# Gate diagonals for the final combine built inside the Pool scatter loop, and the dispatch scatters of the pipelined phase spread out

A Trainium2 kernel in raw Bass, reviewed for correctness before it was run.

## The reference

~~~python
import numpy as np
import jax
import jax.numpy as jnp
def _softmax(x, axis=-1):
    return jax.nn.softmax(x, axis=axis)
def _gelu(x):
    return jax.nn.gelu(x, approximate=True)
def _silu(x):
    return jax.nn.silu(x)
def _sigmoid(x):
    return jax.nn.sigmoid(x)
def _layernorm(x, axis=-1, eps=1e-05):
    m = jnp.mean(x, axis=axis, keepdims=True)
    v = jnp.var(x, axis=axis, keepdims=True)
    return (x - m) / jnp.sqrt(v + eps)
def _scatter_add(tgt, idx, src, axis=0):
    return tgt.at[idx].add(src)
def _segment_sum(src, seg, n):
    return jax.ops.segment_sum(src, seg, n)
kernel_name = 'mk_flamingo_gated_d1_seqx_r8_33b8e8'
def setup_inputs(seed: int=0):
    np.random.seed(seed)
    _w = jnp.asarray
    def _rec_inputs():
        import jax
        import jax.numpy as jnp
        _rk = jax.random.key(seed)
        x = 0.0002417 + 0.9998 * jax.random.normal(jax.random.fold_in(_rk, 1), (32, 128, 128), jnp.float32)
        _lenS = 128 - jax.random.randint(jax.random.fold_in(_rk, 7), (32,), 0, max(1, 128 // 4) + 1, jnp.int32)
        _lenS2 = 128 - jax.random.randint(jax.random.fold_in(_rk, 8), (32,), 0, max(1, 128 // 4) + 1, jnp.int32)
        _ctx_1024P = jax.random.normal(jax.random.fold_in(_rk, 11), (32, 16, 128), jnp.float32)
        _ctx_1024c = jax.random.dirichlet(jax.random.fold_in(_rk, 511), 0.3 * jnp.ones((16,), jnp.float32), (32, 128))
        _ctx_1024t = jnp.einsum('bsk,bkd->bsd', _ctx_1024c, _ctx_1024P)
        _ctx_1024t = _ctx_1024t * jax.lax.rsqrt(jnp.mean(jnp.square(_ctx_1024t)) + 1e-12) * 0.953939
        ctx_1024 = 7.22013e-05 + 1.00017 * (_ctx_1024t + 0.3 * jax.random.normal(jax.random.fold_in(_rk, 611), (32, 128, 128), jnp.float32))
        _g = jax.random.normal(jax.random.fold_in(_rk, 9001), (2, 1), jnp.float32)
        _g = jnp.sign(_g) * jnp.maximum(jnp.abs(_g), 1.0) + (_g == 0) * 1.0
        g_xattn = _g[0]
        g_ffn = _g[1]
        return (x, ctx_1024, g_xattn, g_ffn)
    x, ctx_1024, g_xattn, g_ffn = _rec_inputs()
    def _L0_xattn_setup():
        import jax, jax.numpy as jnp
        import numpy as np
        EMBED_SIZE = 128
        HEADS = 16
        HEAD_DIM = EMBED_SIZE // HEADS
        key = jax.random.key(seed)
        k1, k2, k3, k4 = jax.random.split(key, 4)
        N, L = (4, 256)
        return {'values': jax.random.normal(k1, (N, L, EMBED_SIZE), dtype=jnp.float32), 'keys': jax.random.normal(k2, (N, L, EMBED_SIZE), dtype=jnp.float32), 'query': jax.random.normal(k3, (N, L, EMBED_SIZE), dtype=jnp.float32), 'w_out': jax.random.normal(k4, (EMBED_SIZE, EMBED_SIZE), dtype=jnp.float32) * (1.0 / np.sqrt(EMBED_SIZE)), 'b_out': jnp.zeros((EMBED_SIZE,), dtype=jnp.float32)}
    _L0_xattn_all = _L0_xattn_setup()
    _L0_xattn_in = {k: v for k, v in _L0_xattn_all.items() if k in ('w_out', 'b_out')}
    del _L0_xattn_all
    def _L0_ffn_setup():
        import jax, jax.numpy as jnp
        import numpy as np
        B, S, D, F, E, K = (2, 256, 128, 512, 8, 2)
        key = jax.random.key(seed)
        ks = jax.random.split(key, 5)
        x = jax.random.normal(ks[0], (B, S, D), dtype=jnp.float32)
        Wg = jax.random.normal(ks[1], (D, E), dtype=jnp.float32) * 0.02
        W1 = jax.random.normal(ks[2], (E, D, F), dtype=jnp.float32) * 0.02
        b1 = jnp.zeros((E, F), dtype=jnp.float32)
        W2 = jax.random.normal(ks[3], (E, F, D), dtype=jnp.float32) * 0.02
        b2 = jnp.zeros((E, D), dtype=jnp.float32)
        return {'x': x, 'Wg': Wg, 'W1': W1, 'b1': b1, 'W2': W2, 'b2': b2}
    _L0_ffn_all = _L0_ffn_setup()
    _L0_ffn_in = {k: v for k, v in _L0_ffn_all.items() if k in ('Wg', 'W1', 'b1', 'W2', 'b2')}
    del _L0_ffn_all
    return {'x': x, 'ctx_1024': ctx_1024, 'g_xattn': g_xattn, 'g_ffn': g_ffn, 'L0_xattn_w_out': _L0_xattn_in['w_out'], 'L0_xattn_b_out': _L0_xattn_in['b_out'], 'L0_ffn_Wg': _L0_ffn_in['Wg'], 'L0_ffn_W1': _L0_ffn_in['W1'], 'L0_ffn_b1': _L0_ffn_in['b1'], 'L0_ffn_W2': _L0_ffn_in['W2'], 'L0_ffn_b2': _L0_ffn_in['b2']}
def reference(x, ctx_1024, g_xattn, g_ffn, L0_xattn_w_out, L0_xattn_b_out, L0_ffn_Wg, L0_ffn_W1, L0_ffn_b1, L0_ffn_W2, L0_ffn_b2):
    import jax
    import jax.numpy as jnp
    def _L0_xattn_ref(values, keys, query, w_out, b_out):
        import jax, jax.numpy as jnp
        import numpy as np
        EMBED_SIZE = 128
        HEADS = 16
        HEAD_DIM = EMBED_SIZE // HEADS
        N, q_len, _ = query.shape
        v_len = values.shape[1]
        k_len = keys.shape[1]
        v = values.reshape(N, v_len, HEADS, HEAD_DIM)
        k = keys.reshape(N, k_len, HEADS, HEAD_DIM)
        q = query.reshape(N, q_len, HEADS, HEAD_DIM)
        energy = jnp.einsum('nqhd,nkhd->nhqk', q, k)
        attn = jax.nn.softmax(energy / jnp.sqrt(jnp.float32(EMBED_SIZE)), axis=3)
        out = jnp.einsum('nhql,nlhd->nqhd', attn, v).reshape(N, q_len, EMBED_SIZE)
        return out @ w_out.T + b_out
    def _L0_ffn_ref(x, Wg, W1, b1, W2, b2):
        import jax, jax.numpy as jnp
        import numpy as np
        B, S, D, F, E, K = (2, 256, 128, 512, 8, 2)
        b, s, d = x.shape
        e = Wg.shape[1]
        T = b * s
        C = 2 * K * T // e
        xt = x.reshape(T, d)
        logits = xt.astype(jnp.float32) @ Wg.astype(jnp.float32)
        gates = jax.nn.softmax(logits, axis=-1)
        idx1 = jnp.argmax(gates, axis=-1)
        mask1 = jax.nn.one_hot(idx1, e, dtype=gates.dtype)
        gate1 = jnp.sum(gates * mask1, axis=-1)
        logits2 = jnp.where(mask1 > 0, -jnp.inf, logits)
        idx2 = jnp.argmax(logits2, axis=-1)
        mask2 = jax.nn.one_hot(idx2, e, dtype=gates.dtype)
        gate2 = jnp.sum(gates * mask2, axis=-1)
        denom = gate1 + gate2 + 1e-09
        w1 = gate1 / denom
        w2 = gate2 / denom
        p1 = jnp.cumsum(mask1, axis=0) - mask1
        pos1 = jnp.sum(p1 * mask1, axis=-1).astype(jnp.int32)
        off = jnp.sum(mask1, axis=0)
        p2 = jnp.cumsum(mask2, axis=0) - mask2 + off[None, :]
        pos2 = jnp.sum(p2 * mask2, axis=-1).astype(jnp.int32)
        keep1 = (pos1 < C).astype(xt.dtype)
        keep2 = (pos2 < C).astype(xt.dtype)
        pos1 = jnp.clip(pos1, 0, C - 1)
        pos2 = jnp.clip(pos2, 0, C - 1)
        xe = jnp.zeros((e, C, d), dtype=xt.dtype)
        xe = xe.at[idx1, pos1].add(xt * keep1[:, None])
        xe = xe.at[idx2, pos2].add(xt * keep2[:, None])
        h = jax.nn.gelu(jnp.einsum('ecd,edf->ecf', xe, W1) + b1[:, None, :], approximate=False)
        ye = jnp.einsum('ecf,efd->ecd', h, W2) + b2[:, None, :]
        out = ye[idx1, pos1] * (w1 * keep1)[:, None] + ye[idx2, pos2] * (w2 * keep2)[:, None]
        return out.reshape(b, s, d)
    x = x + jnp.tanh(g_xattn[0]) * _L0_xattn_ref(ctx_1024, ctx_1024, _layernorm(x, axis=-1), L0_xattn_w_out, L0_xattn_b_out)
    x = x + jnp.tanh(g_ffn[0]) * _L0_ffn_ref(_layernorm(x, axis=-1), L0_ffn_Wg, L0_ffn_W1, L0_ffn_b1, L0_ffn_W2, L0_ffn_b2)
    return x
_drawn_inputs = setup_inputs
def setup_inputs(seed=0):
    import zlib
    import numpy as np
    out = dict(_drawn_inputs(seed))
    spreads = {'L0_xattn_b_out': (0.0, 0.1), 'L0_ffn_b1': (0.0, 0.542), 'L0_ffn_b2': (0.0, 0.1)}
    factors = {}
    for name, (base, spread) in spreads.items():
        noise = np.random.default_rng([zlib.crc32(name.encode()), seed]).standard_normal(out[name].shape)
        drawn = base * np.exp(spread * noise) if base else spread * noise
        out[name] = jnp.asarray(drawn.astype(out[name].dtype))
    for name, factor in factors.items():
        out[name] = (out[name] * factor).astype(out[name].dtype)
    return out
~~~

## The kernel before

This version passed the check below.

Parts that the change does not touch are left out, as marked.

~~~python
from contextlib import ExitStack
import concourse.bass as bass
from concourse import mybir
F32 = mybir.dt.float32
BF16 = mybir.dt.bfloat16
I32 = mybir.dt.int32
U32 = mybir.dt.uint32
ALU = mybir.AluOpType
ACT = mybir.ActivationFunctionType
AX = mybir.AxisListType
P = 128
HD = 8
LN_EPS = 1e-5
GATE_EPS = 1e-9
def flamingo_layer(nc, x, ctx, g_xattn, g_ffn, w_out, b_out, Wg, W1, b1, W2, b2, out):
    B, S, D = x.shape
    E = Wg.shape[1]
    FF = W1.shape[2]
    T = B * S
    K = 2
    CAP = 2 * K * T // E
    H = D // HD
    G = 4
    J = H // G
    KQ = 4
    NX = 8
    SCALE = 1.0 / float(D) ** 0.5
    NF = FF // P
    MID = T
    REGION = 2 * T + P
    PAD_ROW = E * REGION
    NT = K * T // P + E - 1
    NI, NV = NT // 4, NT % 4
    assert NV == 3 and NT * P > K * T + (E - 1) * (P - 1) and S == P and D == P
    ROW = D + 1
    NZ = K * T // (4 * P)
    assert NZ == 3 * 5 + 1
    CH = 4
    CHUNKS = (0, 2, 8, 14, 20, 26, B)
    NC = B // CH
    xs_dram = nc.dram_tensor("expert_rows", [PAD_ROW + P, ROW], F32, kind="Internal").ap()
    y_dram = nc.dram_tensor("choice_rows", [K * T, D], F32, kind="Internal").ap()
    with ExitStack() as es:
        def sb(name, shape, dt=F32):
            return es.enter_context(nc.sbuf_tensor(name, shape, dt))
        def sem(name):
            return es.enter_context(nc.semaphore(name))
        S_ALL = es.enter_context(nc.psum_tensor("max_scores", [P, 1024], F32))
        E_ALL = es.enter_context(nc.psum_tensor("main_scores", [P, 2048], F32))
        M0 = es.enter_context(nc.psum_tensor("mixed0", [P, 512], F32))
        M1 = es.enter_context(nc.psum_tensor("mixed1", [P, 512], F32))
        S_BANK = [S_ALL[:, 512 * i:512 * i + 512] for i in range(2)]
        E_BANK = [E_ALL[:, 512 * i:512 * i + 512] for i in range(4)]
# ... lines 54 to 78 left out
        ED = FF + D + NF
# ... lines 80 to 136 left out
        tile_i = sb("tile_i", [1, NT])
        past = sb("past", [1, NT, E])
        past_step = sb("past_step", [1, NT, E])
        tile_e = sb("tile_e", [1, NT])
        tile_r = sb("tile_r", [1, NT])
        tile_r2 = sb("tile_r2", [1, NT])
        tile_r3 = sb("tile_r3", [1, NT])
        tile_r4 = sb("tile_r4", [1, NT])
        expert_tab = sb("expert_tab", [1, NT], I32)
        row_tab = sb("row_tab", [1, NT], I32)
        pad_tab = sb("pad_tab", [1, E], I32)
        xt = sb("xt", [P, 4, ROW])
        dest = sb("dest", [P, 4, 1], U32)
        xtT = sb("xtT", [P, 2, P])
        ex_cur = sb("ex_cur", [P, 4, ED])
        hT = sb("hT", [P, 2, NF, P])
        y_s = sb("y_s", [P, 4, D])
        yc = sb("yc", [P, K, B, D])
        diag = sb("diag", [P, K, B // 2, P])
        kT_high = kT[:, :, :].rearrange("p u k -> p (u k)").bitcast(BF16).rearrange("p (u k two) -> p u k two", u=KQ, two=2)[:, :, :, 1]
        qT_high = qT[:, :, :, :].rearrange("p u j q -> p (u j q)").bitcast(BF16).rearrange("p (u j q two) -> p u j q two", u=KQ, j=J, two=2)[:, :, :, :, 1]
        QK_T = M0[:, 0:2 * P]
        PLACE, CARRY = M0[:, 0:2 * E], M0[:, 2 * E:4 * E]
        O_T = M0[:, 2 * P:4 * P].rearrange("p (x k) -> p x k", k=16)
        O_ALL = M1[:, 0:2 * P]
        A_T, X_T, MAX_T = M1[:, 0:P], M1[:, P:2 * P], M1[:, 256:256 + P // 2].bitcast(BF16)
        PROJ, LOGIT = M0[:, 64:64 + D], M0[:, 192:192 + E]
        X_BANK, H_BANK, Y_BANK = S_BANK, E_BANK[0:2], E_BANK[2:4]
        iota_done, const_done, chain = sem("iota_done"), sem("const_done"), sem("chain")
        pool_const = sem("pool_const")
        gate_loaded, w_loaded, moe_loaded = sem("gate_loaded"), sem("w_loaded"), sem("moe_loaded")
        x_loaded = [sem(f"x_loaded{k}") for k in range(len(CHUNKS) - 1)]
        ctx_loaded = [sem(f"ctx_loaded{k}") for k in range(len(CHUNKS) - 1)]
        wout_ordered = sem("wout_ordered")
        tanh_done, woutT_psum, b1T_psum, prep_done = sem("tanh_done"), sem("woutT_psum"), sem("b1T_psum"), sem("prep_done")
        zeroed = sem("zeroed")
        row_done, negmax_clear = sem("row_done"), sem("negmax_clear")
# ... lines 174 to 181 left out
        xn2_ready, xn2T_psum, xn2T_ready = sem("xn2_ready"), sem("xn2T_psum"), sem("xn2T_ready")
        logit_ready, lg_done, chosen_done = sem("logit_ready"), sem("lg_done"), sem("chosen_done")
        top_max, top_idx = sem("top_max"), sem("top_idx")
        cum_ready, slot_done = sem("cum_ready"), sem("slot_done")
        place_done, carry_done, picked, ids_done = sem("place_done"), sem("carry_done"), sem("picked"), sem("ids_done")
        row_out = [sem(f"row_out{u}") for u in range(NX)]
        gexp_ready, gexp_done = sem("gexp_ready"), sem("gexp_done")
        pad_tab_done = sem("pad_tab_done")
        table_done, pads_out = sem("table_done"), sem("pads_out")
        xt_loaded = [sem(f"xt_loaded{v}") for v in range(4)]
        xt_psum, xtT_ready, ex_ready, dest_ready = sem("xt_psum"), sem("xtT_ready"), sem("ex_ready"), sem("dest_ready")
        h_psum, hT_ready, y_psum = sem("h_psum"), sem("hT_ready"), sem("y_psum")
        y_ready = [sem(f"y_ready{v}") for v in range(4)]
        y_out = [sem(f"y_out{v}") for v in range(4)]
        yc_loaded = [sem(f"yc_loaded{k}") for k in range(NC)]
        gates_done = sem("gates_done")
        first_added, fin_done = sem("first_added"), sem("fin_done")
        act_fin_done = sem("act_fin_done")
        diag_done, sum_psum = sem("diag_done"), sem("sum_psum")
        stored = sem("stored")
        def at(s, scale=1, plus=0):
            return s * scale + plus
        def wait(eng, semaphore, value):
            if isinstance(value, int) and value < 1:
                return
            eng.wait_ge(semaphore, value)
        def wait_alone(eng, semaphore, value):
            eng.wait_ge(const_done, 1)
            eng.wait_ge(semaphore, value)
        def cols(s, width=P):
            return slice(s * width, s * width + width)
        def chunk_due(s):
            return CHUNKS.index(s) if s in CHUNKS[:-1] else None
        N_AT, X_AT, A_AT, M_AT, B_AT, P_AT, Q_AT, C_AT, W_AT, R_AT, K_AT, D_AT = 2, 1, 0, -1, -3, -4, -5, -6, -7, -8, -9, -10
        def pipeline(step):
            for t in range(-N_AT, B - D_AT):
                step(t, *[t + k if 0 <= t + k < B else None for k in (N_AT, X_AT, A_AT, M_AT, B_AT, P_AT, Q_AT, C_AT, W_AT, R_AT, K_AT, D_AT)])
        PREP_AT = 0
        def gone(t, stage):
            return max(0, min(B, t + stage))
        def write_pads(eng, experts):
            eng.wait_ge(pad_tab_done, 1)
            ends = [eng.value_load(pad_tab[0:1, e:e + 1], min_val=0, max_val=PAD_ROW) for e in experts]
            for u in range(NX):
                eng.wait_ge(row_out[u], 32 * (B // NX))
            for r in ends:
                eng.dma_start(xs_dram[bass.ds(r, P), :], pad[:, :]).then_inc(pads_out, 16)
        def tiles(eng, early, front, back):
            def turn(i, v, end=4 + 2):
# ... lines 231 to 245 left out
        def _(sp):
# ... lines 247 to 283 left out
            pipeline(step)
            sp.dma_start(xs_dram[PAD_ROW:PAD_ROW + P, :], pad[:, :]).then_inc(pads_out, 16)
            write_pads(sp, range(0, E, 2))
            sp.wait_ge(table_done, 1)
            first_rows = [sp.value_load(row_tab[0:1, v:v + 1], min_val=0, max_val=PAD_ROW) for v in range(4)]
            sp.wait_ge(pads_out, 16 * (E + 1))
            for v in range(4):
                sp.dma_start(xt[:, v, :], xs_dram[bass.ds(first_rows[v], P), :]).then_inc(xt_loaded[v], 16)
            def load_tile(i, v):
                t = i * 4 + v
                wait(sp, xt_psum, t - 3)
                wait(sp, dest_ready, t - 3)
                r = sp.value_load(row_tab[0:1, bass.ds(t, 1)], min_val=0, max_val=PAD_ROW)
                sp.dma_start(xt[:, v, :], xs_dram[bass.ds(r, P), :]).then_inc(xt_loaded[v], 16)
            with sp.Fori(1, NI) as i:
                for v in range(4):
# ... lines 300 to 302 left out
            for v in range(4):
                sp.wait_ge(y_out[v], 16 * (NI + (v < NV)))
            yv = y_dram[0:K * T, :].rearrange("(c p b) d -> c p b d", c=K, p=P)
            for k in range(NC):
                for c in range(K):
                    sp.dma_start(yc[:, c, CH * k:CH * k + CH, :], yv[c, :, CH * k:CH * k + CH, :]).then_inc(yc_loaded[k], 16)
            ov = out.rearrange("b s d -> s b d")
            for k in range(NC):
                sp.wait_ge(fin_done, CH // 2 * (k + 1))
                sp.wait_ge(act_fin_done, k + 1)
                sp.dma_start(ov[:, CH * k:CH * k + CH, :], xa[:, CH * k:CH * k + CH, :]).then_inc(stored, 16)
            sp.wait_ge(stored, 16 * NC)
        @block.gpsimd
        def _(pool):
# ... lines 317 to 319 left out
            nc.gpsimd.iota(lane_i[:, :], [[-1, J]], base=P, channel_multiplier=1)
            nc.gpsimd.memset(neg_half[:, :], -0.5).then_inc(iota_done, 1)
            nc.gpsimd.memset(negmax[:, :, :, :], 0.0).then_inc(negmax_clear, 1)
            def constants():
                for j in range(2):
                    nc.gpsimd.memset(values[:, :, :, j, :, 16 * (1 - j):16 * (2 - j)], 0.0)
                    nc.gpsimd.memset(values[:, :, :, j, :, 16 * j + HD:16 * j + 16], 1.0)
                nc.gpsimd.iota(ids[:, :, :], [[1, B], [T, 2]], base=0, channel_multiplier=B)
                nc.gpsimd.iota(pair_i[:, :, :], [[-1, E], [1, E]], base=0, channel_multiplier=0)
                nc.gpsimd.iota(tile_i[:, :], [[1, NT]], base=0, channel_multiplier=0, allow_small_or_imprecise_dtypes=True)
                nc.gpsimd.iota(pad[:, D:D + 1].bitcast(I32), [[0, 1]], base=K * T, channel_multiplier=1)
                nc.gpsimd.memset(pad[:, 0:D], 0.0)
                nc.gpsimd.memset(every[:, 0, :], 1.0)
                nc.gpsimd.memset(every[:, 1, :], -1.0)
                for t in (carry[:, 1, :], carry0[:, :]):
                    nc.gpsimd.iota(t.rearrange("p (k e) -> p k e", k=2), [[-1, 2], [REGION, E]], base=MID, channel_multiplier=0,
                                   allow_small_or_imprecise_dtypes=True)
                nc.gpsimd.memset(zeros[:, :], 0.0).then_inc(pool_const, 1)
            def step(t, n, x, a, m, b, p, q, c, w, r, k, d):
                if d is not None:
                    pool.wait_ge(slot_done, at(d, 1, 1))
                    pool.wait_ge(ids_done, at(d, 1, 1))
                    pool.wait_ge(xn2_ready, at(d, 1, 1))
                    for i in range(2):
                        nc.gpsimd.indirect_dma_start(
                            xs_dram, bass.IndirectOffsetOnAxis(ap=slot_i[:, d % NX, i:i + 1], axis=0),
                            xrow[:, d % NX, i, :], None).then_inc(row_out[d % NX], 16)
                if b is not None:
                    if b == 0:
                        pool.wait_ge(prep_done, 3)
                    pool.wait_ge(xn_ready, at(b, 1, 1))
                    nc.gpsimd.tensor_tensor(x_all[:, cols(b)], x_all[:, cols(b)], bias_out[:, :], ALU.add).then_inc(xb_done, 1)
                if b is not None:
                    if b == 0:
                        pool.wait_ge(pool_const, 1)
                    if chunk_due(b) is not None:
                        pool.wait_ge(ctx_loaded[chunk_due(b)], 16)
                    wait(pool, o_ready, at(b, 1, -1))
                    by_strip = ctx_all[:, cols(b)].rearrange("p (g s j d) -> p s g j d", g=G, s=2, j=2)
                    for j in range(2):
                        last = nc.gpsimd.tensor_copy(values[:, b % 2, :, j, :, 16 * j:16 * j + HD], by_strip[:, :, :, j, :])
                    last.then_inc(values_ready, 1)
                if n is not None:
                    pool.wait_ge(ln1_var, at(n, 1, 1))
                    nc.gpsimd.tensor_tensor(rstd1[:, n % 2:n % 2 + 1], ve1[:, n % 2:n % 2 + 1], neg_half[:, :],
                                            ALU.pow).then_inc(ln1_rstd, 1)
                if c is not None:
                    wait(pool, row_out[c % NX], c // NX * 32)
                    nc.gpsimd.tensor_copy(xrow[:, c % NX, :, D:D + 1].bitcast(I32),
                                          ids[:, c:c + 1, :].rearrange("p b k -> p (b k)").unsqueeze(2)).then_inc(ids_done, 1)
                    pool.wait_ge(ln2_var, at(c, 1, 1))
                    nc.gpsimd.tensor_tensor(rstd2[:, c % 2:c % 2 + 1], ve2[:, c % 2:c % 2 + 1], neg_half[:, :],
                                            ALU.pow).then_inc(ln2_rstd, 1)
                if t == PREP_AT:
                    constants()
            pipeline(step)
            pool.wait_ge(gates_done, 1)
            for k in range(NC):
                for c in range(K):
                    for u in range(CH // 2):
                        q = CH * k + CH // 2 + u
                        last = nc.gpsimd.tensor_scalar(diag[:, c, CH // 2 * k + u, :], ident[:, :], gw[:, c, q:q + 1], None, ALU.mult)
            last.then_inc(diag_done, 1)
            pool.wait_ge(zeroed, 16 * NZ)
            last_row = pool.snap(K * T - 1)
            def scatter_tile(i, v):
                wait_alone(pool, y_ready[v], i)
                nc.gpsimd.indirect_dma_start(y_dram, bass.IndirectOffsetOnAxis(ap=dest[:, v, :], axis=0), y_s[:, v, :],
                                             None, bounds_check=last_row, oob_is_err=False).then_inc(y_out[v], 16)
            with pool.Fori(1, NI + 1) as i:
                for v in range(4):
                    scatter_tile(i, v)
            for v in range(NV):
                scatter_tile(NI + 1, v)
        @block.scalar
        def _(act):
            act.wait_ge(gate_loaded, 32)
            nc.scalar.activation(tanh_g[:, :], gates[:, :], ACT.Tanh).then_inc(tanh_done, 1)
            def step(t, n, x, a, m, b, p, q, c, w, r, k, d):
                if b is not None:
                    act.wait_ge(m_psum, at(b, 1, 1))
                    wait(act, attnT_psum, gone(t + 1, C_AT))
                    wait(act, xn2T_psum, gone(t + 1, R_AT))
                    wait(act, e_ready, at(b, G, -G))
                    nc.scalar.copy(mT[:, b % 2, :], MAX_T).then_inc(mT_ready, 1)
                if c is not None:
                    act.wait_ge(attnT_psum, at(c, 1, 1))
                    wait(act, xn2T_psum, gone(t + 1, R_AT))
                    wait(act, proj_ready, at(c, 1, -1))
                    nc.scalar.copy(aT[:, c % 2, :], A_T).then_inc(aT_ready, 1)
                if r is not None:
# ... lines 411 to 413 left out
                if a is not None:
                    if a == 0:
                        act.wait_ge(const_done, 1)
                    act.wait_ge(qkT_psum, at(a, 1, 1))
                    wait(act, e_ready, at(a, G, (1 - KQ) * G))
                    nc.scalar.copy(kT[:, a % KQ, :], QK_T[:, P:2 * P])
                    for j in range(J):
                        last = nc.scalar.activation(qT[:, a % KQ, j, :], QK_T[:, 0:P], ACT.Copy, scale=head_mask[:, j:j + 1])
                    last.then_inc(qkT_ready, 1)
                if b is not None:
                    for g in range(2):
# ... lines 425 to 435 left out
            act.wait_ge(gexp_ready, 1)
            nc.scalar.activation(texp[:, :, :], tdiff[:, :, :], ACT.Exp).then_inc(gexp_done, 1)
            def gelu(i, v):
                t = i * 4 + v
                act.wait_ge(h_psum, t + 1)
                wait(act, y_psum, t - 1)
                for c in range(NF):
                    last = nc.scalar.activation(hT[:, v % 2, c, :], H_BANK[v % 2][:, c * P:c * P + P], ACT.Gelu,
                                                bias=ex_cur[:, v, FF + D + c:FF + D + c + 1])
                last.then_inc(hT_ready, 1)
            for v in range(4):
                gelu(0, v)
# ... lines 448 to 452 left out
            for k in range(NC):
                s = CH * k + CH // 2
                act.wait_ge(sum_psum, k + 1)
                nc.scalar.copy(x_all[:, s * D:(s + CH // 2) * D], E_BANK[k % 4][:, 0:CH // 2 * D]).then_inc(act_fin_done, 1)
        @block.tensor
        def _(pe):
            pe.wait_ge(const_done, 1)
            def prepare():
                pe.wait_ge(w_loaded, 64)
                pe.wait_ge(wout_ordered, 1)
                nc.tensor.transpose(E_BANK[0][:, 0:P], wout_p[:, :], ident[:, :]).then_inc(woutT_psum, 1)
                nc.tensor.transpose(E_BANK[1][:, 0:E * NF], b1_rows[:, :], ident[0:E * NF, 0:E * NF]).then_inc(b1T_psum, 1)
            def step(t, n, x, a, m, b, p, q, c, w, r, k, d):
                if t == PREP_AT + 1:
# ... lines 467 to 469 left out
                def max_scores(s, h):
# ... lines 471 to 474 left out
                    for j in range(J):
                        for g in (2 * h, 2 * h + 1):
                            strip = slice(32 * g, 32 * g + 32)
                            last = nc.tensor.matmul(S_BANK[g % 2][:, j * P:j * P + P], qT_high[strip, s % KQ, j, :],
                                                    kT_high[strip, s % KQ, :], start=True, stop=True)
                    last.then_inc(s_ready, 1)
                wait(pe, oS_ready, gone(t, P_AT))
                if b is not None:
# ... lines 483 to 491 left out
                wait(pe, x1_done, gone(t, C_AT))
                wait(pe, lg_done, gone(t, R_AT))
                wait(pe, carry_done, gone(t, K_AT))
                if a is not None:
                    if chunk_due(a) is not None:
# ... lines 497 to 499 left out
                    nc.tensor.transpose(QK_T[:, 0:P], xn[:, a % 2, :], ident[:, :])
                    nc.tensor.transpose(QK_T[:, P:2 * P], ctx_all[:, cols(a)], ident[:, :]).then_inc(qkT_psum, 1)
                if b is not None:
                    wait(pe, exp_done, at(b, G))
# ... lines 504 to 508 left out
                    for j in range(J):
                        for g in range(G):
# ... lines 511 to 513 left out
                            if j == J - 1:
                                last.then_inc(e_ready, 1)
                max_scores(m, 1)
                wait(pe, qkT_ready, gone(t + 1, A_AT))
                if c is not None:
                    pe.wait_ge(aT_ready, at(c, 1, 1))
                    nc.tensor.matmul(PROJ, aT[:, c % 2, :], woutT[:, :], start=True, stop=True).then_inc(proj_ready, 1)
                if r is not None:
                    pe.wait_ge(xn2T_ready, at(r, 1, 1))
                    nc.tensor.matmul(LOGIT, xn2T[:, r % 2, :], wg_sb[:, :], start=True, stop=True).then_inc(logit_ready, 1)
                if q is not None:
                    pe.wait_ge(oS_ready, at(q, 1, 1))
                    for h2 in range(2):
                        last = nc.tensor.transpose(M0[:, (2 + h2) * P:(3 + h2) * P], oS[:, q % 2, h2 * P:h2 * P + P], ident[:, :])
                    last.then_inc(oT_psum, 1)
                if k is not None:
                    pe.wait_ge(chosen_done, at(k, 1, 1))
                    for i in range(2):
                        nc.tensor.matmul(PLACE[:, i * E:i * E + E], before[:, i, :], chosen[:, k % 2, i, :], start=True, stop=True)
                        last = nc.tensor.matmul(CARRY[:, i * E:i * E + E], every[:, i, :], chosen[:, k % 2, i, :], start=True, stop=True)
                    last.then_inc(cum_ready, 1)
                if p is not None:
                    pe.wait_ge(exp_done, at(p, G, G))
                    pe.wait_ge(values_ready, at(p, 1, 1))
                    wait(pe, mT_ready, gone(t + 1, B_AT))
                    wait(pe, aT_ready, gone(t + 1, C_AT))
                    wait(pe, xn2T_ready, gone(t + 1, R_AT))
                    for h2 in range(2):
                        for j in range(2):
                            head = (2 * h2 + j) * P
                            for g in range(G):
                                last = nc.tensor.matmul(O_ALL[32 * g:32 * g + 32, h2 * P:h2 * P + P], values[:, p % 2, h2, j, g, :],
                                                        probs[:, p % 2, g, head:head + P],
                                                        start=(j == 0), stop=(j == 1), skip_group_check=True)
                    last.then_inc(o_ready, 1)
                max_scores(a, 0)
            pipeline(step)
            pe.wait_ge(table_done, 1)
            pe.wait_ge(moe_loaded, 16 * 9)
            def early(i, v):
                t = i * 4 + v
                pe.wait_ge(xt_loaded[v], i * 16 + 16)
                wait(pe, xtT_ready, t - 1)
                nc.tensor.transpose(X_BANK[v % 2][:, 0:P], xt[:, v, 0:D], ident[:, :]).then_inc(xt_psum, 1)
            def front(i, v):
                t = i * 4 + v
                pe.wait_ge(xtT_ready, t + 1)
                pe.wait_ge(ex_ready, t + 1)
                wait(pe, hT_ready, t - 1)
                for c in range(NF):
                    last = nc.tensor.matmul(H_BANK[v % 2][:, c * P:c * P + P], ex_cur[:, v, c * P:c * P + P],
                                            xtT[:, v % 2, :], start=True, stop=True)
                last.then_inc(h_psum, 1)
            def back(i, v):
                t = i * 4 + v
                e = pe.value_load(expert_tab[0:1, bass.ds(t, 1)], min_val=0, max_val=E - 1)
                pe.wait_ge(hT_ready, t + 1)
                if v >= 2:
                    pe.wait_ge(y_ready[v - 2], i + 1)
                else:
                    wait(pe, y_ready[v + 2], i)
                for c in range(NF):
                    last = nc.tensor.matmul(Y_BANK[v % 2][:, 0:D], hT[:, v % 2, c, :],
                                            w2_sb[:, bass.ds(e * (NF * D) + c * D, D)], start=(c == 0), stop=(c == NF - 1))
                last.then_inc(y_psum, 1)
            tiles(pe, early, front, back)
            pe.wait_ge(diag_done, 1)
            for v in (2, 3):
                pe.wait_ge(y_ready[v], NI + (v < NV))
            for k in range(NC):
                s = CH * k + CH // 2
                wait(pe, act_fin_done, k - 3)
                nc.tensor.matmul(E_BANK[k % 4][:, 0:CH // 2 * D], ident[:, :], x_all[:, s * D:(s + CH // 2) * D],
                                 start=True, stop=False, skip_group_check=True)
                pe.wait_ge(yc_loaded[k], 16 * K)
                for u in range(CH // 2):
                    for c in range(K):
                        last = nc.tensor.matmul(E_BANK[k % 4][:, u * D:u * D + D], diag[:, c, CH // 2 * k + u, :], yc[:, c, s + u, :],
                                                start=False, stop=(c == K - 1), skip_group_check=True)
                last.then_inc(sum_psum, 1)
        @block.vector
        def _(dve):
            links = [0]
            def link(ins):
                links[0] += 1
                ins.then_inc(chain, 1)
                dve.wait_ge(chain, links[0])
            dve.wait_ge(iota_done, 1)
            V = nc.vector
            V.tensor_scalar(ident[:, :], diff_i[:, :], 0.0, None, ALU.is_equal)
            V.tensor_scalar(ident_b[:, :], diff_i[:, :], 0.0, None, ALU.is_equal)
            V.tensor_scalar(before[:, 0, :], diff_i[:, :], 0.0, None, ALU.is_gt)
            V.tensor_scalar(before[:, 1, :], diff_i[:, :], 0.0, -1.0, ALU.is_gt, ALU.mult)
            V.tensor_copy(iota8[:, :], col_i[:, 0:8])
            V.tensor_scalar(row_head[:, :], row_i[:, :], 3, 3, ALU.logical_shift_right, ALU.bitwise_and).then_inc(row_done, 1)
            V.tensor_scalar(lane_low[:, :], lane_i[:, :], 31, None, ALU.bitwise_and).then_inc(row_done, 1)
            dve.wait_ge(row_done, 2)
            V.tensor_tensor(head_mask[:, :], row_head[:, :], col_i[:, 0:J], ALU.is_equal)
            V.tensor_scalar(pick[:, :, :], lane_low[:, :].unsqueeze(2).to_broadcast([P, J, P]), 0.0, None, ALU.is_equal).then_inc(const_done, 1)
            dve.wait_ge(const_done, 1)
            dve.wait_ge(negmax_clear, 1)
# ... lines 615 to 618 left out
            def scale_weights():
# ... lines 620 to 622 left out
                dve.wait_ge(woutT_psum, 1)
                V.tensor_scalar(woutT[:, :], E_BANK[0][:, 0:P], tanh_g[:, 0:1], None, ALU.mult).then_inc(prep_done, 1)
                V.tensor_scalar(bias_out[:, :], bias_out[:, :], tanh_g[:, 0:1], None, ALU.mult).then_inc(prep_done, 1)
                dve.wait_ge(b1T_psum, 1)
                V.tensor_copy(ex_sb[:, :, FF + D:ED], E_BANK[1][:, 0:E * NF].rearrange("p (e c) -> p e c", e=E)).then_inc(prep_done, 1)
            def ln_aggr(mv, st, ve, u, aggr_sem, count, var_sem):
                V.bn_aggr(mv[:, u, :], st[:, u, :]).then_inc(aggr_sem, 1)
                dve.wait_ge(aggr_sem, count)
                V.tensor_scalar(ve[:, u:u + 1], mv[:, u, 1:2], LN_EPS, None, ALU.add).then_inc(var_sem, 1)
            def step(t, n, x, a, m, b, p, q, c, w, r, k, d):
# ... lines 633 to 648 left out
                if k is not None:
                    dve.wait_ge(top_idx, at(k, 1, 1))
                    V.tensor_tensor(chosen[:, k % 2, :, :], iota8[:, :].unsqueeze(1).to_broadcast([P, 2, E]),
                                    topi[:, k % 2, 0:2].unsqueeze(2).to_broadcast([P, 2, E]), ALU.is_equal).then_inc(chosen_done, 1)
                if x is not None:
                    dve.wait_ge(ln1_rstd, at(x, 1, 1))
                    wait(dve, qkT_psum, at(x, 1, -1))
                    V.tensor_scalar(xn[:, x % 2, :], x_all[:, cols(x)], mv1[:, x % 2, 0:1],
                                    rstd1[:, x % 2:x % 2 + 1], ALU.subtract, ALU.mult).then_inc(xn_ready, 1)
                if n is not None:
                    if chunk_due(n) is not None:
                        dve.wait_ge(x_loaded[chunk_due(n)], 16)
                    V.bn_stats(st1[:, n % 2, :], x_all[:, cols(n)]).then_inc(ln1_stats, 1)
                if w is not None:
                    wait(dve, row_out[w % NX], w // NX * 32)
                    dve.wait_ge(ln2_rstd, at(w, 1, 1))
                    V.tensor_scalar(xrow[:, w % NX, :, 0:D], x_all[:, cols(w)].unsqueeze(1).to_broadcast([P, 2, D]),
                                    mv2[:, w % 2, 0:1], rstd2[:, w % 2:w % 2 + 1], ALU.subtract, ALU.mult).then_inc(xn2_ready, 1)
                if n is not None:
                    wait_alone(dve, ln1_stats, at(n, 1, 1))
                    ln_aggr(mv1, st1, ve1, n % 2, ln1_aggr, at(n, 1, 1), ln1_var)
                maximum(1)
                wait(dve, proj_ready, gone(t + 1, C_AT))
                wait(dve, logit_ready, gone(t + 1, R_AT))
                wait(dve, oT_psum, gone(t + 1, Q_AT))
                wait(dve, cum_ready, gone(t + 1, K_AT))
                if q is not None:
                    V.reciprocal(rsum[:, q % 2, :], O_T[:, :, HD]).then_inc(rsum_done, 1)
# ... lines 677 to 679 left out
                if q is not None:
                    dve.wait_ge(rsum_done, at(q, 1, 1))
                    wait(dve, attnT_psum, at(q, 1, -1))
                    V.tensor_tensor(attn[:, q % 2, :].rearrange("p (x k) -> p x k", k=HD), O_T[:, :, 0:HD],
                                    rsum[:, q % 2, :].unsqueeze(2).to_broadcast([P, H, HD]), ALU.mult).then_inc(attn_ready, 1)
                if r is not None:
                    V.tensor_copy(lg[:, r % 2, :], LOGIT).then_inc(lg_done, 1)
# ... lines 687 to 699 left out
                if k is not None:
                    dve.wait_ge(place_done, at(k, 1, 1))
                    V.tensor_tensor(place2[:, :, :], place[:, :, :], chosen[:, k % 2, :, :], ALU.mult).then_inc(picked, 1)
                    dve.wait_ge(picked, at(k, 1, 1))
                    wait(dve, row_out[k % NX], k // NX * 32)
                    with nc.allow_low_precision("one number that isn't zero, a whole one"):
                        V.tensor_reduce(slot_i[:, k % NX, :], place2[:, :, :], AX.X, ALU.add).then_inc(slot_done, 1)
            pipeline(step)
            V.tensor_tensor(tdiff[:, :, :], top_all[:, :, :], top_all[:, :, 0:1].to_broadcast([P, B, 8]), ALU.subtract).then_inc(gexp_ready, 1)
            dve.wait_ge(carry_done, B)
            last_carry = carry[0:1, (B - 1) % 2, :]
# ... lines 711 to 726 left out
            link(V.tensor_tensor(past[:, :, :], tile_i[:, :].unsqueeze(2).to_broadcast([1, NT, E]),
                                 t_end[:, :].unsqueeze(1).to_broadcast([1, NT, E]), ALU.is_ge))
            link(V.tensor_reduce(tile_e[:, :], past[:, :, 0:E - 1], AX.X, ALU.add))
            link(V.tensor_copy(expert_tab[:, :], tile_e[:, :]))
            link(V.tensor_tensor(past_step[:, :, 0:E - 1], past[:, :, 0:E - 1],
                                 r_step[:, 0:E - 1].unsqueeze(1).to_broadcast([1, NT, E - 1]), ALU.mult))
            link(V.tensor_reduce(tile_r[:, :], past_step[:, :, 0:E - 1], AX.X, ALU.add))
            link(V.scalar_tensor_tensor(out=tile_r2[:, :], in0=tile_i[:, :], scalar=float(P), in1=tile_r[:, :], op0=ALU.mult, op1=ALU.add))
            link(V.tensor_scalar(tile_r3[:, :], tile_r2[:, :], r_off[:, 0:1], float(-PAD_ROW), ALU.add, ALU.add))
            link(V.tensor_scalar(tile_r[:, :], past[:, :, E - 1], -1.0, 1.0, ALU.mult, ALU.add))
            link(V.tensor_tensor(tile_r4[:, :], tile_r3[:, :], tile_r[:, :], ALU.mult))
            V.tensor_scalar(row_tab[:, :], tile_r4[:, :], float(PAD_ROW), None, ALU.add).then_inc(table_done, 1)
            dve.wait_ge(gexp_done, 1)
            link(V.tensor_reduce(gsum[:, :], texp[:, :, :], AX.X, ALU.add))
            link(V.tensor_scalar(gden[:, :], gsum[:, :], GATE_EPS, 1.0, ALU.mult, ALU.add))
            link(V.tensor_tensor(gden2[:, :], gden[:, :], texp[:, :, 1], ALU.add))
            link(V.reciprocal(grec[:, :], gden2[:, :]))
            link(V.tensor_scalar(gw[:, 0, :], grec[:, :], tanh_g[:, 1:2], None, ALU.mult))
            V.tensor_tensor(gw[:, 1, :], gw[:, 0, :], texp[:, :, 1], ALU.mult).then_inc(gates_done, 1)
            dve.wait_ge(moe_loaded, 16 * 9)
            def early(i, v):
                t = i * 4 + v
                e = dve.value_load(expert_tab[0:1, bass.ds(t, 1)], min_val=0, max_val=E - 1)
                wait(dve, y_ready[v], i)
                wait(dve, hT_ready, t - 3)
                V.tensor_copy(ex_cur[:, v, :], ex_sb[:, bass.ds(e, 1), :].rearrange("p e f -> p (e f)")).then_inc(ex_ready, 1)
                dve.wait_ge(xt_psum, t + 1)
                V.tensor_copy(xtT[:, v % 2, :], X_BANK[v % 2][:, 0:P]).then_inc(xtT_ready, 1)
                wait(dve, xt_loaded[v], i * 16 + 16)
                wait(dve, y_out[v], i * 16)
                V.tensor_copy(dest[:, v, :], xt[:, v, D:D + 1].bitcast(U32)).then_inc(dest_ready, 1)
            def back(i, v):
                t = i * 4 + v
                dve.wait_ge(y_psum, t + 1)
                V.tensor_tensor(y_s[:, v, :], Y_BANK[v % 2][:, 0:D], ex_cur[:, v, FF:FF + D], ALU.add).then_inc(y_ready[v], 1)
            tiles(dve, early, lambda i, v: None, back)
            dve.wait_ge(gates_done, 1)
            for k in range(NC):
                dve.wait_ge(yc_loaded[k], 16 * K)
                mine = range(CH * k, CH * k + CH // 2)
                for s in mine:
                    V.scalar_tensor_tensor(out=x_all[:, cols(s)], in0=yc[:, 0, s, :], scalar=gw[:, 0, s:s + 1], in1=x_all[:, cols(s)],
                                           op0=ALU.mult, op1=ALU.add).then_inc(first_added, 1)
                for u, s in enumerate(mine):
                    dve.wait_ge(first_added, CH // 2 * k + u + 1)
                    V.scalar_tensor_tensor(out=x_all[:, cols(s)], in0=yc[:, 1, s, :], scalar=gw[:, 1, s:s + 1], in1=x_all[:, cols(s)],
                                           op0=ALU.mult, op1=ALU.add).then_inc(fin_done, 1)
_INS = ['x', 'ctx_1024', 'g_xattn', 'g_ffn', 'L0_xattn_w_out', 'L0_xattn_b_out', 'L0_ffn_Wg', 'L0_ffn_W1', 'L0_ffn_b1',
        'L0_ffn_W2', 'L0_ffn_b2']
def kernel(**inputs):
# ... lines 777 to 782 left out
    for name in _INS:
        a = _np.ascontiguousarray(inputs[name])
        arrays[f"in_{name}_dram"] = a
        args.append(nc.dram_tensor(f"in_{name}_dram", a.shape, _mybir.dt.from_np(a.dtype), kind="ExternalInput").ap())
    shape = inputs["x"].shape
    args.append(nc.dram_tensor("out_0_dram", shape, _mybir.dt.float32, kind="ExternalOutput").ap())
# ... lines 789 to 792 left out
~~~

## The change

The change takes the 32 gate-diagonal multiplies off the stretch before the expert tiles. Pool now builds two diagonals per trip of its scatter loop, in the gaps between scatters, from gate columns that the vector engine packs in advance. The two extra slots that 17 trips produce are padded with zero gates. In the pipelined phase the two row scatters of a block are separated, each held until the tensor engine reaches a set point, so that descriptor work is spread across the step.

~~~diff
--- before.py
+++ after.py
@@ -151,9 +151,10 @@
         ex_cur = sb("ex_cur", [P, 4, ED])
         hT = sb("hT", [P, 2, NF, P])
         y_s = sb("y_s", [P, 4, D])
         yc = sb("yc", [P, K, B, D])
-        diag = sb("diag", [P, K, B // 2, P])
+        diag = sb("diag", [P, 2 * NI, P])
+        gate_col = sb("gate_col", [P, 2 * NI])
         kT_high = kT[:, :, :].rearrange("p u k -> p (u k)").bitcast(BF16).rearrange("p (u k two) -> p u k two", u=KQ, two=2)[:, :, :, 1]
         qT_high = qT[:, :, :, :].rearrange("p u j q -> p (u j q)").bitcast(BF16).rearrange("p (u j q two) -> p u j q two", u=KQ, j=J, two=2)[:, :, :, :, 1]
         QK_T = M0[:, 0:2 * P]
         PLACE, CARRY = M0[:, 0:2 * E], M0[:, 2 * E:4 * E]
@@ -196,9 +197,9 @@
         yc_loaded = [sem(f"yc_loaded{k}") for k in range(NC)]
         gates_done = sem("gates_done")
         first_added, fin_done = sem("first_added"), sem("fin_done")
         act_fin_done = sem("act_fin_done")
-        diag_done, sum_psum = sem("diag_done"), sem("sum_psum")
+        diag_done, sum_psum, gw_done = sem("diag_done"), sem("sum_psum"), sem("gw_done")
         stored = sem("stored")
         def at(s, scale=1, plus=0):
             return s * scale + plus
         def wait(eng, semaphore, value):
@@ -334,17 +335,19 @@
                 for t in (carry[:, 1, :], carry0[:, :]):
                     nc.gpsimd.iota(t.rearrange("p (k e) -> p k e", k=2), [[-1, 2], [REGION, E]], base=MID, channel_multiplier=0,
                                    allow_small_or_imprecise_dtypes=True)
                 nc.gpsimd.memset(zeros[:, :], 0.0).then_inc(pool_const, 1)
+            def scatter_rows(d, i):
+                nc.gpsimd.indirect_dma_start(
+                    xs_dram, bass.IndirectOffsetOnAxis(ap=slot_i[:, d % NX, i:i + 1], axis=0),
+                    xrow[:, d % NX, i, :], None).then_inc(row_out[d % NX], 16)
             def step(t, n, x, a, m, b, p, q, c, w, r, k, d):
                 if d is not None:
                     pool.wait_ge(slot_done, at(d, 1, 1))
                     pool.wait_ge(ids_done, at(d, 1, 1))
                     pool.wait_ge(xn2_ready, at(d, 1, 1))
-                    for i in range(2):
-                        nc.gpsimd.indirect_dma_start(
-                            xs_dram, bass.IndirectOffsetOnAxis(ap=slot_i[:, d % NX, i:i + 1], axis=0),
-                            xrow[:, d % NX, i, :], None).then_inc(row_out[d % NX], 16)
+                    wait(pool, qkT_psum, gone(t + 1, A_AT))
+                    scatter_rows(d, 0)
                 if b is not None:
                     if b == 0:
                         pool.wait_ge(prep_done, 3)
                     pool.wait_ge(xn_ready, at(b, 1, 1))
@@ -358,8 +361,11 @@
                     by_strip = ctx_all[:, cols(b)].rearrange("p (g s j d) -> p s g j d", g=G, s=2, j=2)
                     for j in range(2):
                         last = nc.gpsimd.tensor_copy(values[:, b % 2, :, j, :, 16 * j:16 * j + HD], by_strip[:, :, :, j, :])
                     last.then_inc(values_ready, 1)
+                if d is not None:
+                    wait(pool, cum_ready, gone(t + 1, K_AT))
+                    scatter_rows(d, 1)
                 if n is not None:
                     pool.wait_ge(ln1_var, at(n, 1, 1))
                     nc.gpsimd.tensor_tensor(rstd1[:, n % 2:n % 2 + 1], ve1[:, n % 2:n % 2 + 1], neg_half[:, :],
                                             ALU.pow).then_inc(ln1_rstd, 1)
@@ -372,15 +378,10 @@
                                             ALU.pow).then_inc(ln2_rstd, 1)
                 if t == PREP_AT:
                     constants()
             pipeline(step)
+            nc.gpsimd.memset(gate_col[:, K * B // 2:], 0.0)
             pool.wait_ge(gates_done, 1)
-            for k in range(NC):
-                for c in range(K):
-                    for u in range(CH // 2):
-                        q = CH * k + CH // 2 + u
-                        last = nc.gpsimd.tensor_scalar(diag[:, c, CH // 2 * k + u, :], ident[:, :], gw[:, c, q:q + 1], None, ALU.mult)
-            last.then_inc(diag_done, 1)
             pool.wait_ge(zeroed, 16 * NZ)
             last_row = pool.snap(K * T - 1)
             def scatter_tile(i, v):
                 wait_alone(pool, y_ready[v], i)
@@ -388,8 +389,12 @@
                                              None, bounds_check=last_row, oob_is_err=False).then_inc(y_out[v], 16)
             with pool.Fori(1, NI + 1) as i:
                 for v in range(4):
                     scatter_tile(i, v)
+                    if v % 2 == 0:
+                        j = i * 2 + (v // 2 - 2)
+                        nc.gpsimd.tensor_tensor(diag[:, bass.ds(j, 1), :].rearrange("p j q -> p (j q)"), ident[:, :],
+                                                gate_col[:, bass.ds(j, 1)].to_broadcast([P, P]), ALU.mult).then_inc(diag_done, 1)
             for v in range(NV):
                 scatter_tile(NI + 1, v)
         @block.scalar
         def _(act):
@@ -576,9 +581,9 @@
                     last = nc.tensor.matmul(Y_BANK[v % 2][:, 0:D], hT[:, v % 2, c, :],
                                             w2_sb[:, bass.ds(e * (NF * D) + c * D, D)], start=(c == 0), stop=(c == NF - 1))
                 last.then_inc(y_psum, 1)
             tiles(pe, early, front, back)
-            pe.wait_ge(diag_done, 1)
+            pe.wait_ge(diag_done, K * B // 2)
             for v in (2, 3):
                 pe.wait_ge(y_ready[v], NI + (v < NV))
             for k in range(NC):
                 s = CH * k + CH // 2
@@ -587,9 +592,9 @@
                                  start=True, stop=False, skip_group_check=True)
                 pe.wait_ge(yc_loaded[k], 16 * K)
                 for u in range(CH // 2):
                     for c in range(K):
-                        last = nc.tensor.matmul(E_BANK[k % 4][:, u * D:u * D + D], diag[:, c, CH // 2 * k + u, :], yc[:, c, s + u, :],
+                        last = nc.tensor.matmul(E_BANK[k % 4][:, u * D:u * D + D], diag[:, c * (B // 2) + CH // 2 * k + u, :], yc[:, c, s + u, :],
                                                 start=False, stop=(c == K - 1), skip_group_check=True)
                 last.then_inc(sum_psum, 1)
         @block.vector
         def _(dve):
@@ -741,9 +746,12 @@
             link(V.tensor_scalar(gden[:, :], gsum[:, :], GATE_EPS, 1.0, ALU.mult, ALU.add))
             link(V.tensor_tensor(gden2[:, :], gden[:, :], texp[:, :, 1], ALU.add))
             link(V.reciprocal(grec[:, :], gden2[:, :]))
             link(V.tensor_scalar(gw[:, 0, :], grec[:, :], tanh_g[:, 1:2], None, ALU.mult))
-            V.tensor_tensor(gw[:, 1, :], gw[:, 0, :], texp[:, :, 1], ALU.mult).then_inc(gates_done, 1)
+            V.tensor_tensor(gw[:, 1, :], gw[:, 0, :], texp[:, :, 1], ALU.mult).then_inc(gw_done, 1)
+            dve.wait_ge(gw_done, 1)
+            V.tensor_copy(gate_col[:, 0:K * B // 2].rearrange("p (c k u) -> p c k u", c=K, u=CH // 2),
+                          gw[:, :, :].rearrange("p c (k u) -> p c k u", u=CH)[:, :, :, CH // 2:CH]).then_inc(gates_done, 1)
             dve.wait_ge(moe_loaded, 16 * 9)
             def early(i, v):
                 t = i * 4 + v
                 e = dve.value_load(expert_tab[0:1, bass.ds(t, 1)], min_val=0, max_val=E - 1)
~~~

## The check

The check is the build for the chip, then a run in the instruction-level simulator with its race detector on. The run must end, and the outputs must be finite and agree with the reference within bounds. The ways it can end:

A. it passes
B. a data race: two accesses to the same memory (SBUF, PSUM or DRAM) that nothing orders, a PSUM bank conflict among them
C. a semaphore race: a wait that different increments can meet, or an increment or clear that is not ordered with a wait and can change what the wait sees
D. deadlock or hang: instructions wait on each other for ever, whether the build finds the cycle, the simulator stops, or the run times out
E. NaN or inf turns up in an output or on the way
F. wrong values: finite, but they differ from the reference by more than the check allows
G. a read of memory that was never written or still holds another tile's data, or an access out of bounds
H. the build refuses the kernel: no space, an operand or instruction that the hardware rules do not allow, or a check of the builder such as low-precision accumulation
I. the chip stops the program with an error

## The review, before the run

**New Pool waits (deadlock).** `wait(pool, qkT_psum, gone(t + 1, A_AT))` asks for t+1 increments, clipped to 32. PE gives one per `a`, and `a` = t.
- That transpose needs `xn` from DVE step t-1, which needs `ln1_rstd` from Pool step t-2.
- `wait(pool, cum_ready, gone(t + 1, K_AT))` asks for t-8, which is `k` = t-9, PE's block in the same step.
- Pool work behind the waits is `xb_done` and `values_ready` for b = t-3, `ln1_rstd` for n = t+2, and `ln2_rstd` for c = t-6. At step t, PE's `p` needs block t-4, DVE's `x` needs t+1, and DVE's `w` needs t-7. All come from Pool step t-1 or earlier.
- In the drain both targets clip to 32, which both semaphores reach. No cycle found.

**Split scatters.** Both still follow the `slot_done`, `ids_done` and `xn2_ready` waits. Each block still adds 32 to `row_out[d % NX]`. Slot reuse in `xrow` and `slot_i` still waits for whole multiples of 32, and `write_pads` for 128. Safe.

**Gate columns.** Destination index c*16 + 2k + u takes `gw` column 4k + 2 + u. This matches the old `q = CH * k + CH // 2 + u` and the new PE index `c * (B // 2) + CH // 2 * k + u`, at most 31. The copy waits for `gw_done` after the `gw[:, 1, :]` write, and the earlier half is covered by `link`. Pool waits for `gates_done` before reading columns 0..31. Safe.

**Loop counts.** i runs 1..17 and j = 2i-2, 2i-1, so j = 0..33, inside `2 * NI` = 34. PE waits `diag_done, K * B // 2` = 32, met at i = 16, v = 2 by a single in-order producer. The last two increments touch slots PE never reads. Safe.

**Operands.** Two register-held slices in one instruction, and a [P, 1] column broadcast to [P, P], look legal. Similar forms exist with `ex_sb` and `top_all`. SBUF grows by 1,024 + 136 bytes per partition. The omitted allocations prevent an exact total, so a small space risk remains.

**Padding columns (least trust).** `nc.gpsimd.memset(gate_col[:, K * B // 2:], 0.0)` writes columns 32 and 33 on Pool and carries no increment. Pool's `tensor_tensor` reads column 32 at i = 17, v = 0, and column 33 at v = 2.
- `gates_done` comes from DVE and `zeroed` from DMAs. Neither says that Pool's memset finished.
- `y_ready[v]` comes from DVE. DVE does wait `y_out`, which belongs to DMAs that Pool issued after the memset. Issuing a DMA does not prove that an earlier compute instruction completed; this kernel itself waits `ids_done` on Pool before its scatters.
- Pool's only compute increments after the memset are `diag_done`. Only PE waits for them, after its tiles, and nothing returns to Pool.

So only Pool program order joins write and read. The rest of the code does not lean on that:
- Pool waits its own `pool_const`.
- DVE waits its own `y_ready[v]` before overwriting `ex_cur`.
- The vector chain uses `link` throughout.

The Trainium skill (GPSIMD Engine Reference) says that consecutive Pool instructions are not a barrier between cores and that completion gates only what waits on the semaphore. In mitigation, each core reads only partitions it wrote, 32 diagonals lie between, and the affected slots never reach an output. A detector that accepts program order within Pool would pass this. One that requires a semaphore edge reports `gate_col`. An increment on the memset and a Pool wait would close it.

**Numerics.** Multiplying `ident` by a broadcast column gives the same products as the old per-partition scalar. No NaN source: the padding is written before it is read in program order.

Chances: A 0.41, B 0.46, C 0.02, D 0.03, E 0.01, F 0.01, G 0.02, H 0.04, I 0.00.

Forecast: B

## The result

The version failed with a data race.

~~~text
RaceCondition: Single-core race (core 0)
READ(gate_col) without proper synchronization with prior op WRITE(gate_col) which is Pool instruction #282, but this READ is only synchronized with Pool instructions through #273.
Prior Instruction I-1168 :  PL Memset out=[dt.float32@gate_col_set+32:[[34, 128], [1, 2]]] mode=Const constant=0 
Current Instruction I-1181 :  PL TensorTensor out=[dt.float32@diag_set:R[Pool_tmp_1194][[4352, 128], [1, 128]]] in=[dt.float32@ident_set:[[128, 128], [1, 128]], dt.float32@gate_col_set:R[Pool_tmp_1188][[34, 128], [0, 128]]] op=AluOpType.mult  update:S[diag_done]++1
~~~

## The repair

A later version passed the same check. Against the failing version:

~~~diff
--- before.py
+++ after.py
@@ -329,18 +329,19 @@
                 nc.gpsimd.iota(pair_i[:, :, :], [[-1, E], [1, E]], base=0, channel_multiplier=0)
                 nc.gpsimd.iota(tile_i[:, :], [[1, NT]], base=0, channel_multiplier=0, allow_small_or_imprecise_dtypes=True)
                 nc.gpsimd.iota(pad[:, D:D + 1].bitcast(I32), [[0, 1]], base=K * T, channel_multiplier=1)
                 nc.gpsimd.memset(pad[:, 0:D], 0.0)
                 nc.gpsimd.memset(every[:, 0, :], 1.0)
                 nc.gpsimd.memset(every[:, 1, :], -1.0)
                 for t in (carry[:, 1, :], carry0[:, :]):
                     nc.gpsimd.iota(t.rearrange("p (k e) -> p k e", k=2), [[-1, 2], [REGION, E]], base=MID, channel_multiplier=0,
                                    allow_small_or_imprecise_dtypes=True)
+                nc.gpsimd.memset(gate_col[:, K * B // 2:], 0.0)
                 nc.gpsimd.memset(zeros[:, :], 0.0).then_inc(pool_const, 1)
             def scatter_rows(d, i):
                 nc.gpsimd.indirect_dma_start(
                     xs_dram, bass.IndirectOffsetOnAxis(ap=slot_i[:, d % NX, i:i + 1], axis=0),
                     xrow[:, d % NX, i, :], None).then_inc(row_out[d % NX], 16)
             def step(t, n, x, a, m, b, p, q, c, w, r, k, d):
                 if d is not None:
                     pool.wait_ge(slot_done, at(d, 1, 1))
                     pool.wait_ge(ids_done, at(d, 1, 1))
@@ -373,19 +374,18 @@
                     wait(pool, row_out[c % NX], c // NX * 32)
                     nc.gpsimd.tensor_copy(xrow[:, c % NX, :, D:D + 1].bitcast(I32),
                                           ids[:, c:c + 1, :].rearrange("p b k -> p (b k)").unsqueeze(2)).then_inc(ids_done, 1)
                     pool.wait_ge(ln2_var, at(c, 1, 1))
                     nc.gpsimd.tensor_tensor(rstd2[:, c % 2:c % 2 + 1], ve2[:, c % 2:c % 2 + 1], neg_half[:, :],
                                             ALU.pow).then_inc(ln2_rstd, 1)
                 if t == PREP_AT:
                     constants()
             pipeline(step)
-            nc.gpsimd.memset(gate_col[:, K * B // 2:], 0.0)
             pool.wait_ge(gates_done, 1)
             pool.wait_ge(zeroed, 16 * NZ)
             last_row = pool.snap(K * T - 1)
             def scatter_tile(i, v):
                 wait_alone(pool, y_ready[v], i)
                 nc.gpsimd.indirect_dma_start(y_dram, bass.IndirectOffsetOnAxis(ap=dest[:, v, :], axis=0), y_s[:, v, :],
                                              None, bounds_check=last_row, oob_is_err=False).then_inc(y_out[v], 16)
             with pool.Fori(1, NI + 1) as i:
                 for v in range(4):
~~~

## Which parts matter

Each of these was run through the same check:

- only the part of the repair at lines 338 to 338 (from `nc.gpsimd.memset(zeros[:, :], 0.0).then_inc(pool_const, 1)`) of the failing version: failed with a data race, as before
- only the part of the repair at lines 382 to 382 (from `nc.gpsimd.memset(gate_col[:, K * B // 2:], 0.0)`) of the failing version: read memory that it had not written, or went out of bounds ("RuntimeError: Attempt to read data for sbuf tensor gate_col (id: 107) accessed memory that's uninitialized")

## Why

**The fault.** The change pads `gate_col` with two zero columns by `nc.gpsimd.memset(gate_col[:, K * B // 2:], 0.0)`. This writes columns 32 and 33 on Pool, after the pipelined phase, and carries no increment. The reader is also on Pool: the `tensor_tensor` in the loop takes `gate_col[:, bass.ds(j, 1)].to_broadcast([P, P])`. With i from 1 to 17, `j = i * 2 + (v // 2 - 2)` runs from 0 to 33, so the last trip reads both padding columns.

No wait on Pool between the two covers the memset. `gates_done`, `const_done` (inside `wait_alone`) and `y_ready[v]` come from DVE, and `zeroed` from DMAs. The only Pool compute increments after the memset are `diag_done`, and only PE waits for those. Program order on Pool is all that joins the write to the read, and the detector does not accept that.

**The message.** It names the memset as Pool instruction #282 and says that the read is ordered only through #273. A count fits this if waits are not numbered and issued scatters are:
- Pool's last compute in the phase is the `rstd2` instruction for c = 31, at t = 37.
- Steps t = 38 to 41 then issue two scatters each for d = 28 to 31, which is eight.
- 273 + 8 + 1 = 282, so #273 would be that `rstd2` instruction.

Pool is ordered behind it through DVE: DVE waits `ln2_rstd`, increments `xn2_ready`, and Pool waits `xn2_ready` for d = 31.

On that reading, finished DMAs do not move Pool's known position. SP's `write_pads` waits for every `row_out`, and a chain from there reaches `y_ready` and Pool, yet the report stays at #273.

**The repair.** It has two parts, and both are needed.
- The new memset stands just before `nc.gpsimd.memset(zeros[:, :], 0.0).then_inc(pool_const, 1)`. Pool later runs `pool.wait_ge(pool_const, 1)` at b = 0, which is t = 3, after `constants()` at t = 0. The increment of the later memset on the same engine covers the earlier one, as it does for the other constants.
- The old memset is removed. With only the new one added, the old write is still there, still unordered with the read, and the run failed with a data race as before. That the two write the same zeros does not help.
- With only the old memset removed, the run stopped on an uninitialised read of `gate_col`. So the padding columns really are read and must be written.

This is a cure, not a silencing: the surviving write is ordered before its reader by a semaphore wait.

The split scatters, the new waits on `qkT_psum` and `cum_ready`, the `gw_done` copy into columns 0 to 31, the `diag` index and the `diag_done` count of 32 are all unchanged by the repair. They passed with it and have nothing to do with the failure.

**Not settled.** An increment on the late memset with a Pool wait before the loop should also order the pair (not run). Dropping the two surplus diagonals should remove the read itself (not run).

## On a chip

Harm to the output is unlikely. The GPSIMD Engine Reference in the Trainium skill describes stale reads where a Pool instruction reads partitions that a different core wrote, whereas here each core would read only its own partitions; and by the code, slots 32 and 33 of `diag` are never read by PE, whose index ends at 31. No run on a chip is shown.

## The review in hindsight

The review named the fault and chose the right letter, though with A at 0.41 against B at 0.46.

The deciding step was to go through waits on Pool between the memset and the read (all but `const_done`, which also comes from DVE) and ask whose completion each one proves: "Neither says that Pool's memset finished." It then closed the indirect route through `y_out`, by noting that issuing a DMA does not prove that an earlier compute instruction completed. The #273 in the message agrees with that, if the scatters are numbered as counted above. Its remark that the affected slots never reach an output also holds, and it rightly did not take that as a reason for the check to accept the pair.

The one weakness is the near-even split. The review had already found that Pool waits for its own `pool_const` before it touches `values`, and that the vector engine does the same through `link`. Code that passed while carrying such self-waits in each place the review listed was firmer ground for B than the forecast shows. Its suggested fix, an increment and a wait, is sound in kind but was not run; the repair reused an increment and wait already present.

## What to carry to other kernels

When an initialising write is added to an engine's stream, check that its own later read on that same engine is covered by a semaphore wait or an explicit drain; program order on Pool did not satisfy the race detector. Judge each wait between the two by what it proves has completed, and do not count a wait on another engine's increment as proof unless a chain of waits leads from the write's completion to that increment, as `xn2_ready` does here for `rstd2`. That a DMA issued after the write has finished was no such proof here. One place to look for a setup write is ahead of a compute instruction on the same engine whose increment the reader's engine already waits for before the read. A loop rounded up past the useful count reads its padding for real, so the padding must be both written and ordered, even if the result is thrown away.
